# A change to a kernel

A Trainium2 kernel in raw Bass. Each change is traced through the code before it is run; then its result is given, and at the end why.

## The inputs

From the reference program:

~~~python
kernel_name = 'mk_flamingo_gated_d1_seqx_r4_3d1105'
~~~

The reference program's inputs, by name, type and shape:

~~~text
x: float32 [2, 512, 1024]
ctx_4096: float32 [2, 1024, 1024]
g_xattn: float32 [1]
g_ffn: float32 [1]
L0_xattn_x1_scale: float32 [1]
L0_xattn_x1_zp: float32 [1]
L0_xattn_x2_scale: float32 [1]
L0_xattn_x2_zp: float32 [1]
L0_ffn_W_gate: float32 [1024, 8]
L0_ffn_b_gate: float32 [8]
L0_ffn_W_e: float32 [8, 1024, 1024]
L0_ffn_b_e: float32 [8, 1024]
~~~

## The kernel

This version passes the check below. Parts that the changes do not touch are left out, as marked.

~~~python
import concourse.bass as bass
from concourse import mybir
from contextlib import ExitStack
def flamingo_gated_moe(nc, x, ctx_kv, g_xattn, g_ffn, x1_scale, x1_zp, x2_scale, x2_zp,
                       W_gate, b_gate, W_e, b_e, out):
    f32, f32r, bf16, f16 = mybir.dt.float32, mybir.dt.float32r, mybir.dt.bfloat16, mybir.dt.float16
    i32, u32, u8 = mybir.dt.int32, mybir.dt.uint32, mybir.dt.uint8
    ALU, ACT = mybir.AluOpType, mybir.ActivationFunctionType
    AX = mybir.AxisListType
    P = 128
    B, S, D = x.shape
    E = W_e.shape[0]
    KT = D // P
    NT = B * S // P
    TPB = S // P
# ... lines 16 to 28 stand in the diff
    ctx_t = ctx_kv.rearrange("b (k p) d -> (b k) p d", p=P)
    w_t = W_e.rearrange("e (k p) h -> p e k h", p=P)
    y_dram = nc.dram_tensor("y_scratch", (NT * P, D), f32, kind="Internal").ap()
    y_t = y_dram.rearrange("(n p) d -> n p d", p=P)
    ctx = ExitStack()
    with ctx:
        def sb(name, shape, dt):
            return ctx.enter_context(nc.sbuf_tensor(name, shape, dt))
        def sem(name):
            return ctx.enter_context(nc.semaphore(name))
        KB = 1024
        arena = sb("arena", [P, 200 * KB], u8)
        base = nc.sbuf_base - 200 * KB
        def at(name, shape, dt, off):
            return nc.alloc_sbuf_tensor_at(name, shape, dt, offset=base + off)
        WHI, WLO, STG, YT, GB, RES, BIA = 0, 64 * KB, 128 * KB, 160 * KB, 176 * KB, 184 * KB, 192 * KB
        w_hi = at("w_hi", [P, 2 * WSZ], f32r, WHI)
        w_lo = at("w_lo", [P, 2 * WSZ], f32r, WLO)
        stage = at("stage", [P, KT, D], f32, STG)
        yT_hi = [at(f"yT_hi{q}", [P, KT, P], f32r, YT + 4 * KB * q) for q in range(2)]
        yT_lo = [at(f"yT_lo{q}", [P, KT, P], f32r, YT + 8 * KB + 4 * KB * q) for q in range(2)]
        y_rows = [at(f"y_rows{q}", [P, D], f32, GB + 4 * KB * q) for q in range(2)]
# ... lines 51 to 58 stand in the diff
        y = [at(f"y{q}", [P, D], f32, GB + 4 * KB * q) for q in range(2)]
        CB = 6
        corr = stage[:, CB:CB + B, :]
        u8x = sb("u8x", [P, 2, D], u8)
        u8c = at("u8c", [P, 2, D], u8, RES + 4 * KB)
        ident_b = sb("ident_b", [P, P], bf16)
# ... lines 65 to 80 stand in the diff
        INV1, INV2, D1, D2, C1, C1D1, C1D2, C1KDD, C2, TX, TF, TMP = range(12)
# ... lines 82 to 106 stand in the diff
        tab = sb("tab", [P, 3 * NS + E + 1], i32)
        NEED, WOFF, NXT, BAS = 0, NS, 2 * NS, 3 * NS
# ... lines 109 to 111 left out
        sidx = sb("sidx", [P, 2], u32)
        ps = [ctx.enter_context(nc.psum_tensor(f"ps{i}", [P, HB * 512], f32)) for i in range(2)]
# ... lines 114 to 120 stand in the diff
        s_ctx = [sem(f"ctx_landed{i}") for i in range(CB)]
        s_w = [sem(f"w_landed{c}") for c in range(NCH)]
        s_bias = [sem(f"bias_landed{q}") for q in range(2)]
# ... lines 124 to 126 left out
        s_drv = sem("params_derived")
        s_v = sem("dve_step")
# ... lines 129 to 135 stand in the diff
        s_uc = sem("ctx_quantised")
        s_q2 = sem("q2_ready")
        s_att = sem("attn_in_psum")
# ... lines 139 to 150 stand in the diff
        s_oh = sem("onehots_ready")
        s_R = sem("slot_matrix_ready")
        s_idx_ps = sem("indices_in_psum")
        s_idx = sem("indices_ready")
# ... lines 155 to 160 stand in the diff
        s_eh = sem("slot_yT_hi_ready")
        s_el = sem("slot_yT_lo_ready")
# ... lines 163 to 176 left out
        def entry(eng, field, slot, hi):
            return eng.value_load(tab[0:1, bass.ds(slot + field, 1)], min_val=0, max_val=hi)
        def settle(eng):
# ... lines 180 to 188 stand in the diff
                sp.dma_start(stage[:, k % CB, :], ctx_t[k]).then_inc(s_ctx[k % CB], 16)
            def load_x(i):
                sp.dma_start(xt[:, i, :], x_t[i]).then_inc(s_x[i], 16)
            for i in range(TPB):
                load_x(i)
# ... lines 194 to 217 stand in the diff
                with sp.If(n > 1):
                    sp.wait_ge(s_post, entry(sp, BAS - 1, n, MAX_SLOTS))
                    settle(sp)
                    for q in range(2):
                        with sp.If((n & 1) == q):
                            sp.dma_start(bias[:, q * D:(q + 1) * D],
                                         b_e[bass.ds(n, 1), :].rearrange("a d -> (a d)").partition_broadcast(P)
                                         ).then_inc(s_bias[q], 16)
# ... lines 226 to 228 left out
        def _(pool):
            pool.memset(ident_b[:, :], 0.0)
            pool.memset(ident_f[:, :], 0.0)
            pool.memset(ones_b[:, :], 1.0)
# ... lines 233 to 245 stand in the diff
                               base=0, pattern=[[-1, P]], channel_multiplier=1)
            pool.affine_select(out=ident_f[:, :], in_=ident_f[:, :], compare_op=ALU.not_equal, fill=1.0,
                               base=0, pattern=[[-1, P]], channel_multiplier=1)
            pool.affine_select(out=before[:, :], in_=before[:, :], compare_op=ALU.is_gt, fill=0.0,
                               base=0, pattern=[[1, P]], channel_multiplier=-1)
            pool.affine_select(out=tri[:, :, :], in_=tri[:, :, :], compare_op=ALU.is_gt, fill=0.0,
                               base=0, pattern=[[1, E + 1], [-1, E]], channel_multiplier=0).then_inc(s_const, 1)
            pool.sem_inc(s_resf, 2)
            def centre_ctx(k):
                pool.wait_ge(s_uc, k + 1)
# ... lines 256 to 282 stand in the diff
                settle(pool)
                pool.indirect_dma_start(out=y_rows[q][:, :], out_offset=None, in_=y_dram[:, :],
                                        in_offset=bass.IndirectOffsetOnAxis(ap=gidx[:, q:q + 1], axis=0)
# ... lines 286 to 300 stand in the diff
                                        out_offset=bass.IndirectOffsetOnAxis(ap=sidx[:, q:q + 1], axis=0),
                                        in_=res[q][:, :], in_offset=None, compute_op=ALU.add).then_inc(s_sc, 16)
                pool.wait_ge(s_sc, slot * 16 + 16)
# ... lines 304 to 313 stand in the diff
            def quantise_ctx(k):
                act.wait_ge(s_ctx[k % CB], 16 * (k // CB + 1))
                if k >= 2:
# ... lines 317 to 337 stand in the diff
                               bias=dv(C1KDD)).then_inc(s_corr, 1)
# ... lines 339 to 355 stand in the diff
                    act.wait_ge(s_small, i + 1)
# ... lines 357 to 413 stand in the diff
            act.wait_ge(s_tp, 1)
            evacuate_hi(0, 0)
            act.wait_ge(s_oi, 16 * NT)
            def step(slot, q, turn):
                act.wait_ge(s_tp, slot + 2)
                act.wait_ge(s_mm, slot + 1)
                evacuate_hi(slot + 1, 1 - q)
                nxt = entry(act, NXT, slot, E - 1)
                with act.If(nxt > 0):
                    dst = act.snap((nxt & 1) * WSZ)
                    for c in range(NCH):
                        act.wait_ge(s_w[c], nxt * 16 + 16)
# ... lines 426 to 431 left out
        def _(dve):
            n_steps = [0]
            def link(ins):
                n_steps[0] += 1
                ins.then_inc(s_v, 1)
                dve.wait_ge(s_v, n_steps[0])
            dve.sem_inc(s_free, 2)
            dve.wait_ge(s_par, 16 * 7)
# ... lines 440 to 446 left out
            dve.tensor_scalar(dv(C1D1), dv(C1), dv(D1), None, ALU.mult)
            link(dve.tensor_scalar(dv(C1D2), dv(C1), dv(D2), None, ALU.mult))
# ... lines 449 to 477 stand in the diff
            def x_new(i):
                dve.wait_ge(s_att, i + 2 + i // TPB)
                dve.wait_ge(s_xc, i + 1)
# ... lines 481 to 560 stand in the diff
            s7 = sc26[:, :, 0:E - 1]
            link(dve.tensor_tensor(s7, slot_no, ends, ALU.is_ge))
            link(dve.tensor_reduce(sv[:, 0, :], s7, axis=AX.X, op=ALU.add))
            link(dve.tensor_tensor(s7, slot_no, starts, ALU.is_equal))
            link(dve.tensor_tensor(s7, s7, iota_f[:, 1:E].unsqueeze(1).to_broadcast([P, NS, E - 1]), ALU.mult))
            link(dve.tensor_reduce(sv[:, 1, :], s7, axis=AX.X, op=ALU.add))
# ... lines 567 to 573 stand in the diff
            dve.wait_ge(s_idx_ps, 1)
            link(dve.tensor_copy(sv[:, 4, :], ps_s[:, 0:NS]))
            link(dve.scalar_tensor_tensor(sv[:, 5, :], sv[:, 4, :], -1.0, sv[:, 4, :], ALU.mult, ALU.max))
            dve.tensor_scalar(idx[:, :], sv[:, 5, :], 1.0, -1.0, ALU.max, ALU.add)
            dve.tensor_scalar(weight[:, :], ps_s[:, 0:NS], 0.0, dv(C2), ALU.is_lt, ALU.mult).then_inc(s_idx, 1)
            dve.wait_ge(s_idx, 1)
            dve.wait_ge(s_tab, 1)
# ... lines 581 to 586 stand in the diff
            def step(slot, q, turn):
                dve.wait_ge(s_eh, slot + 2)
                evacuate_lo(1 - q)
# ... lines 590 to 605 stand in the diff
                dve.tensor_tensor(res[q][:, :], ps[q][:, :], bias[:, bass.ds(woff >> 3, D)], ALU.add).then_inc(s_free, 1)
                dve.wait_ge(s_free, slot + 3)
                dve.tensor_scalar(res[q][:, :], res[q][:, :], 0.0, weight[:, bass.ds(slot, 1)],
                                  ALU.max, ALU.mult).then_inc(s_post, 1)
            slots(dve, step)
        @block.tensor
        def _(pe):
            pe.wait_ge(s_const, 1)
            def transpose_q1(i):
                pe.wait_ge(s_q1, i + 1)
                if i >= 1:
                    pe.wait_ge(s_qe, i)
                for k in range(KT):
                    last = pe.transpose(ps_q[:, k, :], q1[:, i % 2, k * P:(k + 1) * P], ident_b[:, :])
                last.then_inc(s_qt, 1)
# ... lines 621 to 630 left out
            def attention(i):
# ... lines 632 to 635 left out
                if i >= 2 and u != TPB + 3:
                    pe.wait_ge(s_xn, i - 1 if i != TPB else TPB)
# ... lines 638 to 641 left out
                last.then_inc(s_att, 1)
            def transpose_y(i):
                pe.wait_ge(s_y, i + 1)
                if i >= 1:
                    pe.wait_ge(s_ye, i)
                for k in range(KT):
# ... lines 648 to 692 stand in the diff
                for k in range(KT):
                    last = pe.transpose(ps_y[:, k, :], y_rows[q][:, k * P:(k + 1) * P], ident_f[:, :])
                last.then_inc(s_tp, 1)
            pe.wait_ge(s_tab, 1)
            pe.wait_ge(s_idx_ps, 1)
            pe.sem_inc(s_mm, 1)
            pe.wait_ge(s_g[0], 16)
            transpose_slot(0)
            def step(slot, q, turn):
# ... lines 702 to 708 stand in the diff
                    for lhs, w in ((yT_hi, w_hi), (yT_hi, w_lo), (yT_lo, w_hi)):
                        for h in range(HB):
                            last = pe.matmul(ps[q][:, h * 512:(h + 1) * 512], lhs[q][:, k, :],
# ... lines 712 to 714 left out
                last.then_inc(s_mm, 1)
# ... lines 716 to 737 left out
~~~

## The check

Each version is built for the chip and then run in the instruction-level simulator with its race detector on. The run must end, and the outputs must be finite and agree with the reference within bounds. A version can fail by a data race, a semaphore race, a deadlock, NaN or inf, wrong values, a read of memory that it has not written, or a refusal by the build. The simulator fills memory that was never written with NaN and refuses most reads of bytes that still belong to an earlier tile.

## Change 1, to the kernel above

~~~diff
--- before.py
+++ after.py
@@ -16,13 +16,14 @@
     HB = D // 512
     TOPK = 2
     MAX_SLOTS = (TOPK * NT * P - E) // P + E
-    NS = MAX_SLOTS + 3
+    NS = MAX_SLOTS + 4
     QMID = 128.0
     EPS = 1e-5
     WSZ = KT * D
     NCH = 4
     CK = KT // NCH
     CW = WSZ // NCH
+    NLO = NCH - 1
     x_t = x.rearrange("b (n p) d -> (b n) p d", p=P)
     out_rows = out.rearrange("b s d -> (b s) d")
     out_t = out.rearrange("b (n p) d -> (b n) p d", p=P)
@@ -51,8 +52,8 @@
         res = [at(f"res{q}", [P, D], f32, RES + 4 * KB * q) for q in range(2)]
         bias = at("bias", [P, 2 * D], f32, BIA)
         xt = at("xt", [P, NT, D], f32, WHI + 32 * KB)
-        onehot = [at(f"onehot{i}", [P, E, P], bf16, WHI + 32 * KB + 4 * KB * i) for i in range(NT)]
-        q1T = at("q1T", [P, NT, KT, P], bf16, WHI + 16 * KB)
+        q1T = at("q1T", [P, NT, KT, P], bf16, WLO)
+        onehot = [at(f"onehot{i}", [P, P, E], bf16, WLO + 2 * KB * i) for i in range(NT)]
         q2 = at("q2", [P, B * KT, D], bf16, WLO + 32 * KB)
         q1 = at("q1", [P, 2, D], bf16, RES)
         yT = [at(f"yT{q}", [P, KT, P], f32, YT + 4 * KB * q) for q in range(2)]
@@ -65,16 +66,15 @@
         ident_f = sb("ident_f", [P, P], f32)
         ones_b = at("ones_b", [P, P], bf16, YT + 8 * KB)
         before = at("before", [P, P], bf16, YT + 8 * KB + 256)
-        iota_f = at("iota_f", [P, P], f32, YT + 8 * KB + 512)
-        iota_b = at("iota_b", [P, P], bf16, YT + 9 * KB)
+        iota_f = at("iota_f", [P, 32], f32, YT + 8 * KB + 512)
         wg = at("wg", [P, KT, E], f32, YT + 10 * KB)
         tri = at("tri", [P, E + 1, E], f32, YT + 10 * KB + 256)
-        R = at("R", [P, NT, E, NS], f16, YT + 11 * KB)
-        cmp = at("cmp", [P, NT, E, NS], f16, RES + 0)
+        iota_pe = at("iota_pe", [P, P, E], bf16, WLO + 16 * KB)
+        iota_se = at("iota_se", [P, NS, NT, E], f16, WLO + 18 * KB)
+        cmp = at("cmp", [P, NS, NT, E], f16, WLO + 22 * KB)
+        R = at("R", [P, NS, NT, E], f16, WLO + 26 * KB)
         tok1 = sb("tok1", [P, NT], f32)
-        tok1m2 = sb("tok1m2", [P, NT], f32)
         back = sb("back", [P, NT], f32)
-        backm = sb("backm", [P, NT], f32)
         par = sb("par", [P, 6], f32)
         bg = sb("bg", [P, E], f32)
         drv = sb("drv", [P, 16], f32)
@@ -82,25 +82,26 @@
         def dv(c):
             return drv[:, c:c + 1]
         eps = sb("eps", [P, 1], f32)
-        st = sb("st", [P, 2, 2, 6], f32)
+        st = sb("st", [P, 2, HB, 6], f32)
         mv = sb("mv", [P, 2, NT, 2], f32)
-        lnv = sb("lnv", [P, 2, NT, 8], f32)
-        VE, STD, RST, T1, T2, NA, BB, AA = range(8)
+        lnv = sb("lnv", [P, 2, 6, NT], f32)
+        STD, RST, T1, T2, AA, BB = range(6)
         rsum = sb("rsum", [P, NT], f32)
-        lg = sb("lg", [P, E], f32)
-        pw = at("pw", [P, 4, E, E], f32, RES + 6 * KB)
-        rank = sb("rank", [P, E], f32)
-        sel = sb("sel", [P, NT, E], bf16)
-        run = sb("run", [P, NT + 1, E], bf16)
-        sgn = sb("sgn", [P, NT, E], f32)
-        pos = sb("pos", [P, E], f32)
-        pH = sb("pH", [P, NT, E], f32)
-        pHi = sb("pHi", [P, E], u8)
+        lg = sb("lg", [P, TPB, E], f32)
+        pw = at("pw", [P, 4, TPB, E, E], bf16, WLO + 30 * KB)
+        rank = sb("rank", [P, TPB, E], f32)
+        sel = sb("sel", [P, NT + 1, E], bf16)
+        flip = sb("flip", [P, TPB, E], f32)
+        sgn = sb("sgn", [P, NT, E], f16)
+        nback = sb("nback", [P, TPB, E], f32)
+        pos = sb("pos", [P, TPB, E], f32)
+        pH = sb("pH", [P, NT, E], u8)
         pL = sb("pL", [P, NT, E], bf16)
         cnt = sb("cnt", [P, 6, 9], f32)
         cnt8 = sb("cnt8", [P, E], u8)
         tri9 = sb("tri9", [P, E + 1, E], f32)
         sid = sb("sid", [P, NT, E], f32)
+        sid_h = sb("sid_h", [P, NT, E], f16)
         sc26 = at("sc26", [P, NS, E], f32, RES + 7 * KB)
         sv = at("sv", [P, 6, NS], f32, RES + 5 * KB)
         svi = sb("svi", [P, NS], u8)
@@ -114,7 +115,7 @@
         ps_q = ctx.enter_context(nc.psum_tensor("ps_q", [P, KT, P], bf16))
         ps_y = ctx.enter_context(nc.psum_tensor("ps_y", [P, KT, P], f32))
         ps_s = ctx.enter_context(nc.psum_tensor("ps_s", [P, 512], f32))
-        RS_C, GT_C, CU_C, TO_C = 0, 8, 16, 24
+        RS_C, GT_C, CU_C = 0, NT, NT + NT * E
         s_par = sem("params_landed")
         s_wg = sem("gate_landed")
         s_x = [sem(f"x_landed{i}") for i in range(NT)]
@@ -129,7 +130,6 @@
         s_var = [sem("var1_ready"), sem("var2_ready")]
         s_std = [sem("std1_ready"), sem("std2_ready")]
         s_ab = [sem("scale1_ready"), sem("scale2_ready")]
-        s_u = sem("x_quantised")
         s_q1 = sem("q1_ready")
         s_qt = sem("q1T_in_psum")
         s_qe = sem("q1T_ready")
@@ -139,12 +139,13 @@
         s_small = sem("small_in_psum")
         s_sread = sem("small_read")
         s_corr = sem("corr_ready")
-        s_xr = sem("x_plus_rowsum")
         s_xc = sem("x_plus_corr")
         s_xn = sem("x_new_ready")
         s_y = sem("y_ready")
+        s_oa = sem("x_new_with_rowsum")
+        s_rs = sem("rowsums_ready")
         s_oi = sem("x_new_stored")
-        s_ys = sem("y_stored")
+        s_ys = [sem(f"y_stored{q}") for q in range(2)]
         s_yt = sem("yT_in_psum")
         s_ye = sem("yT_ready")
         s_sel = sem("selection_ready")
@@ -155,6 +156,7 @@
         s_tab = sem("schedule_ready")
         s_hi = sem("w_hi_done")
         s_lo = sem("w_lo_done")
+        s_lop = sem("w_lo_last_done")
         s_pool = sem("pool_step")
         s_g = [sem(f"gathered{q}") for q in range(2)]
         s_tp = sem("slot_yT_in_psum")
@@ -180,9 +182,6 @@
             eng.sem_inc(s_settled, 1)
         @block.sync
         def _(sp):
-            for c, src in enumerate((x1_scale, x1_zp, x2_scale, x2_zp, g_xattn, g_ffn)):
-                sp.dma_start(par[:, c:c + 1], src.partition_broadcast(P)).then_inc(s_par, 16)
-            sp.dma_start(bg[:, :], b_gate.partition_broadcast(P)).then_inc(s_par, 16)
             def load_ctx(k):
                 if k >= CB:
                     sp.wait_ge(s_uc, k - CB + 1)
@@ -194,24 +193,35 @@
                 load_ctx(i)
             for k in range(TPB, KT):
                 load_ctx(k)
-            sp.dma_start(wg[:, :, :], W_gate.rearrange("(k p) e -> p k e", p=P)).then_inc(s_wg, 16)
             for i in range(TPB):
                 load_x(TPB + i)
                 load_ctx(KT + i)
+            sp.dma_start(wg[:, :, :], W_gate.rearrange("(k p) e -> p k e", p=P)).then_inc(s_wg, 16)
             for k in range(KT + TPB, 2 * KT):
                 load_ctx(k)
+            def store_x_new(i):
+                sp.wait_ge(s_oa, i + 1)
+                sp.dma_start(out_t[i], xt[:, i, :]).then_inc(s_oi, 16)
             sp.wait_ge(s_uc, B * KT)
-            for c in range(NCH):
-                if c == NCH - 1:
-                    sp.wait_ge(s_xc, NT)
+            for c in range(NLO):
                 sp.dma_start(stage[:, CK * c:CK * (c + 1), :], w_t[:, 0, CK * c:CK * (c + 1), :]).then_inc(s_w[c], 16)
             for e in range(2):
                 sp.dma_start(bias[:, e * D:(e + 1) * D], b_e[e].partition_broadcast(P)).then_inc(s_bias[e], 16)
-            sp.wait_ge(s_tab, 1)
+            for i in range(TPB):
+                store_x_new(i)
+            sp.wait_ge(s_xc, NT)
+            sp.dma_start(stage[:, CK * NLO:, :], w_t[:, 0, CK * NLO:, :]).then_inc(s_w[NLO], 16)
+            for i in range(TPB, NT):
+                store_x_new(i)
+            sp.wait_ge(s_g[1], 16)
             with sp.Fori(1, E) as n:
                 for c in range(NCH):
                     sp.wait_ge(s_hi, n * NCH - NCH + c + 1)
-                    sp.wait_ge(s_lo, n * NCH - NCH + c + 1)
+                    settle(sp)
+                    if c < NLO:
+                        sp.wait_ge(s_lo, n * NLO - NLO + c + 1)
+                    else:
+                        sp.wait_ge(s_lop, n)
                     sp.dma_start(stage[:, CK * c:CK * (c + 1), :],
                                  w_t[:, bass.ds(n, 1), CK * c:CK * (c + 1), :].rearrange("p e k h -> p (e k) h")
                                  ).then_inc(s_w[c], 16)
@@ -233,13 +243,13 @@
             pool.memset(before[:, :], 1.0)
             pool.memset(tri[:, :, :], 1.0)
             pool.memset(eps[:, :], EPS)
-            pool.memset(run[:, 0, :], 0.0)
-            pool.iota(iota_f[:, :], [[1, P]], base=0, channel_multiplier=0, allow_small_or_imprecise_dtypes=True)
-            pool.iota(iota_b[:, :], [[1, P]], base=0, channel_multiplier=0, allow_small_or_imprecise_dtypes=True)
+            pool.memset(sel[:, NT, :], 0.0)
+            pool.iota(iota_f[:, :], [[1, 32]], base=0, channel_multiplier=0, allow_small_or_imprecise_dtypes=True)
             pool.iota(tok1[:, :], [[P, NT]], base=1, channel_multiplier=1, allow_small_or_imprecise_dtypes=True)
-            pool.iota(tok1m2[:, :], [[-2 * P, NT]], base=-2, channel_multiplier=-2, allow_small_or_imprecise_dtypes=True)
-            pool.iota(back[:, :], [[-P, NT]], base=NT * P - 1, channel_multiplier=-1, allow_small_or_imprecise_dtypes=True)
-            pool.iota(backm[:, :], [[P, NT]], base=1 - NT * P, channel_multiplier=1,
+            pool.iota(back[:, :], [[-P, NT]], base=NT * P - 1, channel_multiplier=-1,
+                      allow_small_or_imprecise_dtypes=True)
+            pool.iota(iota_pe[:, :, :], [[1, P], [0, E]], base=0, channel_multiplier=0, allow_small_or_imprecise_dtypes=True)
+            pool.iota(iota_se[:, :, :, :], [[1, NS], [0, NT * E]], base=0, channel_multiplier=0,
                       allow_small_or_imprecise_dtypes=True).then_inc(s_cstep, 1)
             pool.wait_ge(s_cstep, 1)
             pool.affine_select(out=ident_b[:, :], in_=ident_b[:, :], compare_op=ALU.not_equal, fill=1.0,
@@ -256,27 +266,27 @@
                 pool.tensor_scalar(q2[:, k, :], u8c[:, k % 2, :], 1.0, -QMID, ALU.mult, ALU.add).then_inc(s_q2, 1)
             def add_corr(i):
                 pool.wait_ge(s_corr, i // TPB + 1)
-                pool.wait_ge(s_xr, i + 1)
+                if i in (0, TPB):
+                    pool.wait_ge(s_q1, i + TPB)
                 pool.tensor_tensor(xt[:, i, :], xt[:, i, :], corr[:, i // TPB, :], ALU.add).then_inc(s_xc, 1)
-            def split_lo(c):
-                pool.wait_ge(s_hi, c + 1)
-                pool.tensor_tensor(w_lo[:, c * CW:(c + 1) * CW], stage[:, CK * c:CK * (c + 1), :].rearrange("p k h -> p (k h)"),
-                                   w_hi[:, c * CW:(c + 1) * CW].bitcast(f32), ALU.subtract).then_inc(s_lo, 1)
-            for k in range(KT):
+            def add_rowsum(i):
+                if i % TPB == 0:
+                    pool.wait_ge(s_rs, i // TPB + 1)
+                pool.wait_ge(s_y, i + 1)
+                pool.tensor_scalar(xt[:, i, :], xt[:, i, :], 1.0, rsum[:, i:i + 1], ALU.mult, ALU.add).then_inc(s_oa, 1)
+            for k in range(KT + 1):
                 centre_ctx(k)
             add_corr(0)
-            for i in range(NT + 3):
-                if i < TPB:
+            centre_ctx(KT + 1)
+            for i in range(1, NT):
+                add_corr(i)
+                if i <= 3:
                     centre_ctx(KT + 2 * i)
                     centre_ctx(KT + 2 * i + 1)
-                if i + 1 < NT:
-                    add_corr(i + 1)
-                if i == NT:
-                    split_lo(0)
-                if i == NT + 1:
-                    split_lo(1)
-            split_lo(2)
-            split_lo(3)
+                if i >= TPB:
+                    add_rowsum(i - TPB)
+            for i in range(NT - TPB, NT):
+                add_rowsum(i)
             def gather(slot, q, step):
                 pool.tensor_copy(gidx[:, q:q + 1], idx[:, bass.ds(slot, 1)]).then_inc(s_pool, 1)
                 pool.wait_ge(s_pool, step)
@@ -286,15 +296,26 @@
                                         ).then_inc(s_g[q], 16)
             pool.wait_ge(s_idx, 1)
             pool.wait_ge(s_tab, 1)
-            pool.wait_ge(s_ys, 16 * NT)
+            for q in range(2):
+                pool.wait_ge(s_ys[q], 16 * NT // 2)
             pool.wait_ge(s_oi, 16 * NT)
             for q in range(2):
                 gather(q, q, q + 1)
+            def split_lo_last(chunk_no, dst):
+                pool.wait_ge(s_hi, chunk_no)
+                pool.tensor_tensor(w_lo[:, dst], stage[:, CK * NLO:, :].rearrange("p k h -> p (k h)"),
+                                   w_hi[:, dst].bitcast(f32), ALU.subtract).then_inc(s_lop, 1)
+            split_lo_last(NCH, slice(NLO * CW, NCH * CW))
+            pool.wait_ge(s_tp, 1)
+            gather(2, 0, 3)
             def step(slot, q, turn):
-                pool.wait_ge(s_tp, slot + 1)
-                gather(slot + 2, q, slot * 2 + 3)
+                pool.wait_ge(s_tp, slot + 2)
+                gather(slot + 3, 1 - q, slot * 2 + 4)
+                nxt = entry(pool, NXT, slot, E - 1)
+                with pool.If(nxt > 0):
+                    split_lo_last(nxt * NCH + NCH, bass.ds((nxt & 1) * WSZ + NLO * CW, CW))
                 pool.tensor_copy(sidx[:, q:q + 1], idx[:, bass.ds(slot, 1)]).then_inc(s_pool, 1)
-                pool.wait_ge(s_pool, slot * 2 + 4)
+                pool.wait_ge(s_pool, slot * 2 + 5)
                 pool.wait_ge(s_post, slot + 1)
                 settle(pool)
                 pool.indirect_dma_start(out=out_rows[:, :],
@@ -304,10 +325,13 @@
                 pool.sem_inc(s_resf, 1)
             n = slots(pool, step)
             pool.wait_ge(s_sc, n * 16)
-            pool.wait_ge(s_g[0], ((n + 3) >> 1) * 16)
-            pool.wait_ge(s_g[1], ((n + 2) >> 1) * 16)
+            pool.wait_ge(s_g[0], ((n + 4) >> 1) * 16)
+            pool.wait_ge(s_g[1], ((n + 3) >> 1) * 16)
         @block.scalar
         def _(act):
+            for c, src in enumerate((x1_scale, x1_zp, x2_scale, x2_zp, g_xattn, g_ffn)):
+                act.dma_start(par[:, c:c + 1], src.partition_broadcast(P)).then_inc(s_par, 16)
+            act.dma_start(bg[:, :], b_gate.partition_broadcast(P)).then_inc(s_par, 16)
             act.wait_ge(s_par, 16 * 7)
             act.activation(drv[:, TX:TF + 1], par[:, 4:6], ACT.Tanh).then_inc(s_tanh, 1)
             act.wait_ge(s_drv, 1)
@@ -317,21 +341,13 @@
                     act.wait_ge(s_q2, k - 1)
                 act.activation(u8c[:, k % 2, :], stage[:, k % CB, :], ACT.Identity, scale=dv(INV2),
                                bias=par[:, 3:4]).then_inc(s_uc, 1)
-            def std(which, i):
-                act.wait_ge(s_var[which], i + 1)
-                act.activation(lnv[:, which, i, STD:STD + 1], lnv[:, which, i, VE:VE + 1], ACT.Sqrt).then_inc(s_std[which], 1)
-            def quantise_x(i):
-                act.wait_ge(s_ab[0], i + 1)
-                if i >= 2:
-                    act.wait_ge(s_q1, i - 1)
-                act.activation(u8x[:, i % 2, :], xt[:, i, :], ACT.Identity, scale=lnv[:, 0, i, AA:AA + 1],
-                               bias=lnv[:, 0, i, BB:BB + 1]).then_inc(s_u, 1)
+            def std(which, i, n, count):
+                act.wait_ge(s_var[which], count)
+                act.activation(lnv[:, which, STD, i:i + n], mv[:, which, i:i + n, 1], ACT.Sqrt,
+                               bias=eps[:, :]).then_inc(s_std[which], 1)
             def keep_q1T(i):
                 act.wait_ge(s_qt, i + 1)
                 act.activation(q1T[:, i, :, :], ps_q[:, :, :], ACT.Copy).then_inc(s_qe, 1)
-            def add_rowsum(i):
-                act.wait_ge(s_sread, i + 1)
-                act.activation(xt[:, i, :], xt[:, i, :], ACT.Identity, bias=rsum[:, i:i + 1]).then_inc(s_xr, 1)
             def make_corr(b):
                 act.wait_ge(s_att, b * (TPB + 1) + 1)
                 act.activation(corr[:, b, :], ps[(b * (TPB + 1)) % 2][:, :], ACT.Identity, scale=dv(C1D1),
@@ -339,17 +355,12 @@
             def normalise(i):
                 act.wait_ge(s_ab[1], i + 1)
                 if i >= 2:
-                    act.wait_ge(s_ys, 16 * (i - 1))
+                    act.wait_ge(s_ys[i % 2], 16 * (i // 2))
                     act.wait_ge(s_yt, i - 1)
-                act.activation(y[i % 2][:, :], xt[:, i, :], ACT.Identity, scale=lnv[:, 1, i, AA:AA + 1],
-                               bias=lnv[:, 1, i, BB:BB + 1]).then_inc(s_y, 1)
-                if i >= 1:
-                    act.wait_ge(s_oi, 16 * i)
-                    act.wait_ge(s_ys, 16 * i)
-                act.wait_ge(s_xn, i + 1)
-                act.dma_start(out_t[i], xt[:, i, :]).then_inc(s_oi, 16)
+                act.activation(y[i % 2][:, :], xt[:, i, :], ACT.Identity, scale=lnv[:, 1, AA, i:i + 1],
+                               bias=lnv[:, 1, BB, i:i + 1]).then_inc(s_y, 1)
                 act.wait_ge(s_y, i + 1)
-                act.dma_start(y_t[i], y[i % 2][:, :]).then_inc(s_ys, 16)
+                act.dma_start(y_t[i], y[i % 2][:, :]).then_inc(s_ys[i % 2], 16)
             def keep_yT(i):
                 act.wait_ge(s_yt, i + 1)
                 if i >= 2:
@@ -357,57 +368,47 @@
                 act.activation(yT[i % 2][:, :, :], ps_y[:, :, :], ACT.Copy).then_inc(s_ye, 1)
             def split_hi0(c):
                 act.wait_ge(s_w[c], 16)
-                if c == NCH // 2:
-                    act.wait_ge(s_att, NT + B)
                 act.activation(w_hi[:, c * CW:(c + 1) * CW], stage[:, CK * c:CK * (c + 1), :].rearrange("p k h -> p (k h)"),
                                ACT.Copy).then_inc(s_hi, 1)
             quantise_ctx(0)
-            std(0, 0)
             quantise_ctx(1)
-            quantise_x(0)
-            std(0, 1)
+            std(0, 0, 2, 1)
             quantise_ctx(2)
-            quantise_x(1)
-            std(0, 2)
             quantise_ctx(3)
-            quantise_x(2)
-            std(0, 3)
+            keep_q1T(0)
+            std(0, 2, 2, 2)
             quantise_ctx(4)
-            keep_q1T(0)
+            keep_q1T(1)
             quantise_ctx(5)
-            quantise_x(3)
-            keep_q1T(1)
+            keep_q1T(2)
             quantise_ctx(6)
-            keep_q1T(2)
+            keep_q1T(3)
             quantise_ctx(7)
-            keep_q1T(3)
-            add_rowsum(0)
+            std(0, 4, 2, 3)
+            quantise_ctx(KT)
             make_corr(0)
-            for i in range(NT + 2):
-                if i < TPB:
-                    quantise_ctx(KT + 2 * i)
-                    quantise_ctx(KT + 2 * i + 1)
+            quantise_ctx(KT + 1)
+            for i in range(NT + 1):
                 if i == TPB:
                     make_corr(1)
                 if i < NT:
-                    std(1, i)
-                if i < TPB:
-                    std(0, i + TPB)
-                if i + 1 < NT:
-                    add_rowsum(i + 1)
-                if 1 <= i <= NT:
+                    std(1, i, 1, i + 1)
+                if i == 0:
+                    std(0, 6, 2, 4)
+                if 1 <= i:
                     keep_yT(i - 1)
                 if i < NT:
                     normalise(i)
-                if i < TPB:
-                    quantise_x(i + TPB)
-                if 2 <= i < NT - 2:
-                    keep_q1T(i + 2)
-                if i == NT:
+                if i <= 1:
+                    keep_q1T(TPB + 2 * i)
+                    keep_q1T(TPB + 2 * i + 1)
+                if i <= 2:
+                    quantise_ctx(KT + 2 * i + 2)
+                    quantise_ctx(KT + 2 * i + 3)
+                if i == NT - 1:
                     split_hi0(0)
-                    split_hi0(1)
-            split_hi0(2)
-            split_hi0(3)
+            for c in range(1, NCH):
+                split_hi0(c)
             def evacuate_hi(slot, q):
                 act.activation(yT_hi[q][:, :, :], ps_y[:, :, :], ACT.Copy).then_inc(s_eh, 1)
             act.wait_ge(s_tab, 1)
@@ -449,29 +450,36 @@
             dve.tensor_scalar(dv(C1KDD), dv(C1D1), dv(D2), float(D), ALU.mult, ALU.mult).then_inc(s_drv, 1)
             dve.wait_ge(s_drv, 1)
             dve.wait_ge(s_const, 1)
-            def ln(which, i, c):
-                return lnv[:, which, i, c:c + 1]
-            def stats(which, i):
+            def stats(which, i, n_ready):
                 for h in range(HB):
                     last = dve.bn_stats(st[:, which, h, :], xt[:, i, h * 512:(h + 1) * 512])
                 link(last)
-                link(dve.bn_aggr(mv[:, which, i, :], st[:, which, :, :].rearrange("p a b -> p (a b)")))
-                dve.tensor_scalar(ln(which, i, VE), mv[:, which, i, 1:2], EPS, None, ALU.add).then_inc(s_var[which], 1)
-            def scales(which, i):
-                dve.wait_ge(s_var[which], i + 1)
-                dve.wait_ge(s_std[which], i + 1)
-                link(dve.reciprocal(ln(which, i, RST), ln(which, i, STD)))
-                link(dve.tensor_scalar(ln(which, i, T1), ln(which, i, RST), ln(which, i, RST), ln(which, i, VE), ALU.mult, ALU.mult))
-                link(dve.tensor_scalar(ln(which, i, T2), ln(which, i, T1), 0.5, -1.5, ALU.mult, ALU.add))
+                last = dve.bn_aggr(mv[:, which, i, :], st[:, which, :, :].rearrange("p a b -> p (a b)"))
+                if n_ready:
+                    last.then_inc(s_var[which], 1)
+                    dve.wait_ge(s_var[which], n_ready)
+                else:
+                    link(last)
+            def scales(which, i, n, count):
+                v = lambda c: lnv[:, which, c, i:i + n]
+                mean, var = mv[:, which, i:i + n, 0], mv[:, which, i:i + n, 1]
+                dve.wait_ge(s_std[which], count)
+                link(dve.reciprocal(v(RST), v(STD)))
+                link(dve.scalar_tensor_tensor(v(T1), var, eps[:, :], v(RST), ALU.add, ALU.mult))
+                link(dve.scalar_tensor_tensor(v(T2), v(T1), -0.5, v(RST), ALU.mult, ALU.mult))
                 if which == 0:
-                    link(dve.tensor_scalar(ln(which, i, NA), ln(which, i, T2), ln(which, i, RST), dv(INV1), ALU.mult, ALU.mult))
-                    dve.tensor_scalar(ln(which, i, BB), mv[:, which, i, 0:1], ln(which, i, NA), par[:, 1:2], ALU.mult, ALU.add)
+                    link(dve.scalar_tensor_tensor(v(T1), v(T2), 1.5, v(RST), ALU.add, ALU.mult))
+                    link(dve.tensor_scalar(v(AA), v(T1), dv(INV1), None, ALU.mult))
+                    link(dve.scalar_tensor_tensor(v(T2), mean, -1.0, v(AA), ALU.mult, ALU.mult))
+                    last = dve.tensor_scalar(v(BB), v(T2), par[:, 1:2], None, ALU.add)
                 else:
-                    link(dve.tensor_scalar(ln(which, i, NA), ln(which, i, T2), ln(which, i, RST), None, ALU.mult))
-                    dve.tensor_scalar(ln(which, i, BB), mv[:, which, i, 0:1], ln(which, i, NA), None, ALU.mult)
-                dve.tensor_scalar(ln(which, i, AA), ln(which, i, NA), -1.0, None, ALU.mult).then_inc(s_ab[which], 1)
-            def centre_x(i):
-                dve.wait_ge(s_u, i + 1)
+                    link(dve.scalar_tensor_tensor(v(AA), v(T2), 1.5, v(RST), ALU.add, ALU.mult))
+                    last = dve.scalar_tensor_tensor(v(BB), mean, -1.0, v(AA), ALU.mult, ALU.mult)
+                last.then_inc(s_ab[which], 1)
+                dve.wait_ge(s_ab[which], count)
+            def quantise_x(i):
+                link(dve.tensor_scalar(u8x[:, i % 2, :], xt[:, i, :], lnv[:, 0, AA, i:i + 1], lnv[:, 0, BB, i:i + 1],
+                                       ALU.mult, ALU.add))
                 if i >= 2:
                     dve.wait_ge(s_qt, i - 1)
                 dve.tensor_scalar(q1[:, i % 2, :], u8x[:, i % 2, :], 1.0, -QMID, ALU.mult, ALU.add).then_inc(s_q1, 1)
@@ -481,80 +489,92 @@
                 dve.scalar_tensor_tensor(xt[:, i, :], ps[(i + 1 + i // TPB) % 2][:, :], dv(C1), xt[:, i, :],
                                          ALU.mult, ALU.add).then_inc(s_xn, 1)
                 dve.wait_ge(s_xn, i + 1)
-            def select(i):
-                link(dve.tensor_tensor(lg[:, :], ps_s[:, GT_C:GT_C + E], bg[:, :], ALU.add))
-                other = lg[:, :].unsqueeze(1).to_broadcast([P, E, E])
-                own = lg[:, :].unsqueeze(2).to_broadcast([P, E, E])
+            def read_rowsums(b):
+                r = slice(b * TPB, (b + 1) * TPB)
+                dve.tensor_scalar(rsum[:, r], ps_s[:, RS_C + b * TPB:RS_C + (b + 1) * TPB], dv(C1D2), None,
+                                  ALU.mult).then_inc(s_rs, 1)
+            def select(b):
+                r = slice(b * TPB, (b + 1) * TPB)
+                g0 = GT_C + b * TPB * E
+                dve.tensor_tensor(lg[:, :, :], ps_s[:, g0:g0 + TPB * E].rearrange("p (i e) -> p i e", e=E),
+                                  bg[:, :].unsqueeze(1).to_broadcast([P, TPB, E]), ALU.add).then_inc(s_sread, 1)
+                dve.wait_ge(s_sread, 2 * b + 2)
+                other = lg[:, :, :].unsqueeze(2).to_broadcast([P, TPB, E, E])
+                own = lg[:, :, :].unsqueeze(3).to_broadcast([P, TPB, E, E])
+                first = tri[:, 0:E, :].unsqueeze(1).to_broadcast([P, TPB, E, E])
+                link(dve.tensor_tensor(pw[:, 1], other, own, ALU.is_equal))
                 dve.tensor_tensor(pw[:, 0], other, own, ALU.is_gt)
-                link(dve.tensor_tensor(pw[:, 1], other, own, ALU.is_equal))
-                link(dve.tensor_tensor(pw[:, 2], pw[:, 1], tri[:, 0:E, :], ALU.mult))
+                link(dve.tensor_tensor(pw[:, 2], pw[:, 1], first, ALU.mult))
                 link(dve.tensor_tensor(pw[:, 3], pw[:, 2], pw[:, 0], ALU.add))
-                link(dve.tensor_reduce(rank[:, :], pw[:, 3], axis=AX.X, op=ALU.add))
-                link(dve.tensor_scalar(sel[:, i, :], rank[:, :], float(TOPK), None, ALU.is_lt))
-                dve.tensor_tensor(run[:, i + 1, :], run[:, i, :], sel[:, i, :], ALU.add)
-                dve.tensor_scalar(sgn[:, i, :], sel[:, i, :], tok1m2[:, i:i + 1], tok1[:, i:i + 1],
-                                  ALU.mult, ALU.add).then_inc(s_sel, 1)
-                dve.wait_ge(s_sel, i + 1)
-            def positions(i):
-                link(dve.scalar_tensor_tensor(pos[:, :], sel[:, i, :], backm[:, i:i + 1], ps_s[:, CU_C:CU_C + E],
-                                              ALU.mult, ALU.add))
-                link(dve.tensor_scalar(pos[:, :], pos[:, :], back[:, i:i + 1], None, ALU.add))
-                link(dve.tensor_scalar(pHi[:, :], pos[:, :], 1.0 / P, -0.498, ALU.mult, ALU.add))
-                link(dve.tensor_copy(pH[:, i, :], pHi[:, :]))
-                link(dve.scalar_tensor_tensor(pL[:, i, :], pH[:, i, :], -float(P), pos[:, :], ALU.mult, ALU.add))
-                dve.wait_ge(s_oi, 16 * (i + 1))
-                dve.wait_ge(s_y, i + 1)
-                dve.tensor_tensor(onehot[i][:, :, :], pL[:, i, :].unsqueeze(2).to_broadcast([P, E, P]),
-                                  iota_b[:, :].unsqueeze(1).to_broadcast([P, E, P]), ALU.is_equal).then_inc(s_oh, 1)
-            def small(i):
-                dve.wait_ge(s_small, i + 2)
-                if i + 1 < NT:
-                    link(dve.tensor_scalar(rsum[:, i + 1:i + 2], ps_s[:, RS_C:RS_C + 1], dv(C1D2), None, ALU.mult))
-                if 2 <= i < NT + 2:
-                    select(i - 2)
-                if i >= 3:
-                    positions(i - 3)
-                if i < NT + 2:
-                    dve.nop().then_inc(s_sread, 1)
-            for i in range(TPB):
-                dve.wait_ge(s_x[i], 16)
-                stats(0, i)
-                if i >= 1:
-                    scales(0, i - 1)
-                if i >= 2:
-                    centre_x(i - 2)
-            scales(0, TPB - 1)
-            centre_x(TPB - 2)
-            centre_x(TPB - 1)
-            small(-1)
-            for i in range(NT + 3):
-                if i < NT:
-                    x_new(i)
-                    stats(1, i)
-                if i < TPB:
-                    dve.wait_ge(s_x[i + TPB], 16)
-                    stats(0, i + TPB)
-                small(i)
-                if i < NT:
-                    scales(1, i)
-                if i < TPB:
-                    scales(0, i + TPB)
-                if 1 <= i <= TPB:
-                    centre_x(i + TPB - 1)
+                link(dve.tensor_reduce(rank[:, :, :], pw[:, 3], axis=AX.X, op=ALU.add))
+                dve.tensor_scalar(sel[:, r, :], rank[:, :, :], float(TOPK), None, ALU.is_lt).then_inc(s_sel, 1)
+                dve.wait_ge(s_sel, b + 1)
+                link(dve.tensor_scalar(flip[:, :, :], sel[:, r, :], -2.0, 1.0, ALU.mult, ALU.add))
+                dve.tensor_tensor(sgn[:, r, :], flip[:, :, :], tok1[:, r].unsqueeze(2).to_broadcast([P, TPB, E]), ALU.mult)
+                link(dve.scalar_tensor_tensor(nback[:, :, :], rank[:, :, :], float(TOPK),
+                                              back[:, r].unsqueeze(2).to_broadcast([P, TPB, E]), ALU.is_ge, ALU.mult))
+            def positions(b):
+                r = slice(b * TPB, (b + 1) * TPB)
+                c0 = CU_C + b * TPB * E
+                link(dve.tensor_tensor(pos[:, :, :], nback[:, :, :],
+                                       ps_s[:, c0:c0 + TPB * E].rearrange("p (i e) -> p i e", e=E), ALU.add))
+                link(dve.tensor_scalar(pH[:, r, :], pos[:, :, :], 1.0 / P, -0.498, ALU.mult, ALU.add))
+                link(dve.scalar_tensor_tensor(pL[:, r, :], pH[:, r, :], -float(P), pos[:, :, :], ALU.mult, ALU.add))
+            def make_onehots(b):
+                for i in range(b * TPB, (b + 1) * TPB):
+                    dve.tensor_tensor(onehot[i][:, :, :], pL[:, i, :].unsqueeze(1).to_broadcast([P, P, E]),
+                                      iota_pe[:, :, :], ALU.is_equal).then_inc(s_oh, 1)
+            for i in range(0, TPB + 2, 2):
+                for j in (i, i + 1):
+                    dve.wait_ge(s_x[j], 16)
+                    stats(0, j, i // 2 + 1 if j > i else 0)
+                scales(0, i, 2, i // 2 + 1)
+                quantise_x(i)
+                quantise_x(i + 1)
+            for i in range(NT):
+                x_new(i)
+                stats(1, i, i + 1)
+                if i == 0:
+                    for j in (NT - 2, NT - 1):
+                        dve.wait_ge(s_x[j], 16)
+                        stats(0, j, NT // 2 if j == NT - 1 else 0)
+                if i == TPB - 1:
+                    dve.wait_ge(s_small, TPB)
+                    read_rowsums(0)
+                    dve.wait_ge(s_rs, 1)
+                    dve.sem_inc(s_sread, 1)
+                scales(1, i, 1, i + 1)
+                if i == 0:
+                    scales(0, NT - 2, 2, NT // 2)
+                    quantise_x(NT - 2)
+                if i == 1:
+                    quantise_x(NT - 1)
+                if i == TPB + 1:
+                    dve.wait_ge(s_small, TPB + 2)
+                    select(0)
+            dve.wait_ge(s_small, NT)
+            read_rowsums(1)
+            positions(0)
+            dve.wait_ge(s_rs, 2)
+            dve.sem_inc(s_sread, 1)
+            make_onehots(0)
+            dve.wait_ge(s_small, NT + 2)
+            select(1)
+            dve.wait_ge(s_small, NT + 3)
+            positions(1)
+            make_onehots(1)
             count, base_ = cnt[:, 0, 0:E], cnt[:, 1, :]
-            link(dve.tensor_scalar(cnt8[:, :], ps_s[:, TO_C:TO_C + E], 1.0 / P, 0.494, ALU.mult, ALU.add))
+            link(dve.tensor_scalar(cnt8[:, :], ps_s[:, CU_C + NT * E:CU_C + (NT + 1) * E], 1.0 / P, 0.494, ALU.mult, ALU.add))
             link(dve.tensor_scalar(count, cnt8[:, :], 1.0, None, ALU.max))
             link(dve.tensor_tensor(tri9[:, :, :], tri[:, :, :], count.unsqueeze(1).to_broadcast([P, E + 1, E]), ALU.mult))
             link(dve.tensor_reduce(base_, tri9[:, :, :], axis=AX.X, op=ALU.add))
             link(dve.tensor_tensor(sid[:, :, :], pH[:, :, :], count.unsqueeze(1).to_broadcast([P, NT, E]), ALU.is_ge))
             link(dve.scalar_tensor_tensor(sid[:, :, :], sid[:, :, :], 1000.0, pH[:, :, :], ALU.mult, ALU.add))
-            link(dve.tensor_tensor(sid[:, :, :], sid[:, :, :], base_[:, 0:E].unsqueeze(1).to_broadcast([P, NT, E]), ALU.add))
-            te = NT * E
-            flat = lambda a: a.rearrange("p i e -> p (i e)").unsqueeze(2).to_broadcast([P, te, NS])
-            link(dve.tensor_tensor(cmp.ap().rearrange("p i e s -> p (i e) s"), flat(sid[:, :, :]),
-                                   iota_f[:, 0:NS].unsqueeze(1).to_broadcast([P, te, NS]), ALU.is_equal))
-            dve.tensor_tensor(R.ap().rearrange("p i e s -> p (i e) s"), cmp.ap().rearrange("p i e s -> p (i e) s"),
-                              flat(sgn[:, :, :]), ALU.mult).then_inc(s_R, 1)
+            link(dve.tensor_tensor(sid_h[:, :, :], sid[:, :, :], base_[:, 0:E].unsqueeze(1).to_broadcast([P, NT, E]), ALU.add))
+            per_slot = lambda a: a.rearrange("p i e -> p (i e)").unsqueeze(1).to_broadcast([P, NS, NT * E])
+            merged = lambda a: a.ap().rearrange("p s i e -> p s (i e)")
+            link(dve.tensor_tensor(merged(cmp), per_slot(sid_h[:, :, :]), merged(iota_se), ALU.is_equal))
+            dve.tensor_tensor(merged(R), merged(cmp), per_slot(sgn[:, :, :]), ALU.mult).then_inc(s_R, 1)
             slot_no = iota_f[:, 0:NS].unsqueeze(2).to_broadcast([P, NS, E - 1])
             ends = base_[:, 1:E].unsqueeze(1).to_broadcast([P, NS, E - 1])
             starts = base_[:, 0:E - 1].unsqueeze(1).to_broadcast([P, NS, E - 1])
@@ -567,7 +587,7 @@
             link(dve.tensor_scalar(svi[:, :], sv[:, 0, :], 0.5, -0.25, ALU.mult, ALU.add))
             link(dve.tensor_copy(sv[:, 2, :], svi[:, :]))
             link(dve.scalar_tensor_tensor(sv[:, 3, :], sv[:, 2, :], -2.0, sv[:, 0, :], ALU.mult, ALU.add))
-            dve.tensor_scalar(tab[:, NEED:NEED + NS], sv[:, 0, :], float(NCH), float(NCH), ALU.mult, ALU.add)
+            dve.tensor_scalar(tab[:, NEED:NEED + NS], sv[:, 0, :], 1.0, None, ALU.add)
             dve.tensor_scalar(tab[:, WOFF:WOFF + NS], sv[:, 3, :], float(WSZ), None, ALU.mult)
             dve.tensor_copy(tab[:, NXT:NXT + NS], sv[:, 1, :])
             dve.tensor_copy(tab[:, BAS:BAS + E + 1], base_).then_inc(s_tab, 1)
@@ -581,6 +601,12 @@
             def evacuate_lo(q):
                 dve.tensor_tensor(yT_lo[q][:, :, :], ps_y[:, :, :], yT_hi[q][:, :, :].bitcast(f32),
                                   ALU.subtract).then_inc(s_el, 1)
+            def split_lo(c, chunk_no, dst):
+                dve.wait_ge(s_hi, chunk_no)
+                dve.tensor_tensor(w_lo[:, dst], stage[:, CK * c:CK * (c + 1), :].rearrange("p k h -> p (k h)"),
+                                  w_hi[:, dst].bitcast(f32), ALU.subtract).then_inc(s_lo, 1)
+            for c in range(NLO):
+                split_lo(c, c + 1, slice(c * CW, (c + 1) * CW))
             dve.wait_ge(s_eh, 1)
             evacuate_lo(0)
             dve.wait_ge(s_oi, 16 * NT)
@@ -590,16 +616,13 @@
                 nxt = entry(dve, NXT, slot, E - 1)
                 with dve.If(nxt > 0):
                     dst = dve.snap((nxt & 1) * WSZ)
-                    for c in range(NCH):
-                        dve.wait_ge(s_hi, nxt * NCH + c + 1)
-                        dve.tensor_tensor(w_lo[:, bass.ds(dst + c * CW, CW)],
-                                          stage[:, CK * c:CK * (c + 1), :].rearrange("p k h -> p (k h)"),
-                                          w_hi[:, bass.ds(dst + c * CW, CW)].bitcast(f32), ALU.subtract).then_inc(s_lo, 1)
+                    for c in range(NLO):
+                        split_lo(c, nxt * NCH + c + 1, bass.ds(dst + c * CW, CW))
                 woff = entry(dve, WOFF, slot, WSZ)
-                need = entry(dve, NEED, slot, NCH * E)
+                expert1 = entry(dve, NEED, slot, E)
                 for b in range(2):
                     with dve.If(woff == b * WSZ):
-                        dve.wait_ge(s_bias[b], ((need + NCH) >> 3) * 16)
+                        dve.wait_ge(s_bias[b], ((expert1 + 1) >> 1) * 16)
                         settle(dve)
                 dve.wait_ge(s_mm, slot + 2)
                 dve.wait_ge(s_resf, slot + 1)
@@ -648,45 +671,51 @@
                     last = pe.transpose(ps_y[:, k, :], y[i % 2][:, k * P:(k + 1) * P], ident_f[:, :])
                 last.then_inc(s_yt, 1)
             def small(i):
-                if i >= 0:
-                    pe.wait_ge(s_sread, i + 1)
-                if i + 1 < NT:
-                    pe.wait_ge(s_qe, i + 2)
+                for group, reads in ((TPB, 1), (TPB + 2, 2), (NT, 3), (NT + 2, 4)):
+                    if i == group:
+                        pe.wait_ge(s_sread, reads)
+                if i < NT:
                     for k in range(KT):
-                        last = pe.matmul(ps_s[:, RS_C:RS_C + 1], q1T[:, i + 1, k, :], ones_b[:, 0:1],
+                        last = pe.matmul(ps_s[:, RS_C + i:RS_C + i + 1], q1T[:, i, k, :], ones_b[:, 0:1],
                                          start=(k == 0), stop=(k == KT - 1))
                 if 2 <= i < NT + 2:
                     pe.wait_ge(s_ye, i - 1)
+                    g = GT_C + (i - 2) * E
                     for k in range(KT):
-                        last = pe.matmul(ps_s[:, GT_C:GT_C + E], yT[i % 2][:, k, :], wg[:, k, :],
+                        last = pe.matmul(ps_s[:, g:g + E], yT[i % 2][:, k, :], wg[:, k, :],
                                          start=(k == 0), stop=(k == KT - 1))
-                if i >= 3:
-                    pe.wait_ge(s_sel, i - 2)
-                    pe.matmul(ps_s[:, CU_C:CU_C + E], before[:, :], sel[:, i - 3, :], start=True, stop=False)
-                    last = pe.matmul(ps_s[:, CU_C:CU_C + E], ones_b[:, :], run[:, i - 3, :], start=False, stop=True)
-                if i == NT + 2:
-                    last = pe.matmul(ps_s[:, TO_C:TO_C + E], ones_b[:, :], run[:, NT, :], start=True, stop=True)
+                if i in (NT - 1, NT + 2):
+                    b = 0 if i < NT else 1
+                    first, end = b * TPB, TPB if b == 0 else NT + 1
+                    pe.wait_ge(s_sel, b + 1)
+                    cols = lambda a: ps_s[:, CU_C + a * E:CU_C + end * E].rearrange("p (i e) -> p i e", e=E)
+                    pe.matmul(cols(first), before[:, :], sel[:, first:end, :], start=True, stop=False)
+                    for j in range(min(end - 1, NT)):
+                        a = max(first, j + 1)
+                        last = pe.matmul(cols(a), ones_b[:, :], sel[:, j:j + 1, :].to_broadcast([P, end - a, E]),
+                                         start=False, stop=(j == min(end - 1, NT) - 1))
                 last.then_inc(s_small, 1)
             for i in range(TPB):
                 transpose_q1(i)
-            small(-1)
-            pe.wait_ge(s_wg, 16)
             column_sums(0)
             for i in range(NT + 3):
                 if i == TPB:
                     column_sums(1)
                 if i < NT:
                     attention(i)
+                if i == 2:
+                    pe.wait_ge(s_wg, 16)
                 small(i)
-                if 2 <= i < NT - 2:
-                    transpose_q1(i + 2)
+                if i <= 1:
+                    transpose_q1(TPB + 2 * i)
+                    transpose_q1(TPB + 2 * i + 1)
                 if 1 <= i <= NT:
                     transpose_y(i - 1)
             pe.wait_ge(s_R, 1)
             for i in range(NT):
                 pe.wait_ge(s_oh, i + 1)
                 for e in range(E):
-                    last = pe.matmul(ps_s[:, 0:NS], onehot[i][:, e, :], R[:, i, e, :],
+                    last = pe.matmul(ps_s[:, 0:NS], onehot[i][:, :, e], R[:, :, i, e],
                                      start=(i == 0 and e == 0), stop=(i == NT - 1 and e == E - 1))
             last.then_inc(s_idx_ps, 1)
             def transpose_slot(q):
@@ -702,7 +731,9 @@
                 pe.wait_ge(s_g[1 - q], turn * 16 + (16 if q == 0 else 32))
                 pe.wait_ge(s_el, slot + 1)
                 transpose_slot(1 - q)
-                pe.wait_ge(s_lo, entry(pe, NEED, slot, NCH * E))
+                expert1 = entry(pe, NEED, slot, E)
+                pe.wait_ge(s_lo, expert1 * NLO)
+                pe.wait_ge(s_lop, expert1)
                 woff = entry(pe, WOFF, slot, WSZ)
                 pe.wait_ge(s_free, slot + 1)
                 for k in range(KT):
~~~

### Trace

**Step 1. The diff, hunk by hunk.**
- Constants: `NS` becomes `MAX_SLOTS + 4`; `NLO = NCH - 1` is new.
- Layout: `q1T` and `onehot` move to WLO; `iota_pe`, `iota_se`, `cmp`, `R`, `pw` go to WLO+16..32 KB; `iota_f` shrinks.
- Scratch: `lnv`, `lg`, `rank`, `sel`, `sgn`, `pH`, `sid_h` are reshaped per batch.
- `ps_s` columns: RS 8 wide, GT and CU per tile.
- Semaphores: `s_u`, `s_xr` go; `s_oa`, `s_rs`, `s_lop` come; `s_ys` is split in two.
- SP: parameter loads move to ACT; x_new stores move to SP; expert prefetch waits on `s_lo` and `s_lop`.
- Pool: `add_rowsum` arrives, the last w_lo chunk stays, gathers run three slots ahead.
- ACT: std works in pairs, x quantisation leaves, `keep_q1T` is rescheduled.
- DVE: pairwise statistics for the first norm, `quantise_x`, batched select and positions, three w_lo chunks.
- PE: row sums per column, batched cumulative counts, `transpose_q1` rescheduled, slot waits changed.

**Step 2. Does the new layout fit?** `tri` is [P, E+1, E] and `cnt` has 9 columns, which suggests E=8; `ps_s` and RES sizes agree with D=1024, KT=8, and B=2, TPB=4, NT=8. MAX_SLOTS = 2040//128 + 8 = 23, so NS = 27. `q1T` is 8·8·128·2 = 16 KB at WLO, and `onehot[i]` is 2 KB on the bytes of `q1T[i]`. `iota_pe` is 2 KB at 16; `iota_se`, `cmp` and `R` are 27·64·2 = 3456 bytes each inside 4 KB; `pw` is 4·4·64·2 = 2 KB at 30. `q2` starts at 32 KB, so none of these overlaps it. `make_onehots(0)` follows `dve.wait_ge(s_small, NT)`, which comes after attention(7) on PE, and the Trainium skill's TensorE page says matmuls complete in program order. That line closes the reuse of `q1T`.

**Step 3. Are `ps_s` accesses by PE and DVE kept apart?** small(0..3) give `s_small` = 4; DVE reads row sums, then `s_sread` = 1, and small(4) waits for 1. small(5) gives 6; `select(0)` raises `s_sread` to 2, and small(6) waits for 2. small(7) gives 8; `positions(0)` is linked before `s_sread` = 3, and small(8) waits for 3. small(9) gives 10; `select(1)` makes 4, and small(10) waits for 4. The bank handover is sound.

**Step 4. Do the batched counts add up?** b=0: `before` over tiles 0..3, then j=0,1,2 into columns from j+1. b=1: first=4, end=9, j=0..7 with a = max(4, j+1); column 8 takes every tile, since a is never above 8, and `before` adds nothing there because `sel[:, NT, :]` is zero. Only the first matmul has `start=True`, so the bank's bits are cleared once, and the later ones add. Values are right.

**Step 5. The prologue order of ACT, DVE and PE.** PE runs `transpose_q1(0..3)`; each waits `pe.wait_ge(s_qe, i)` for i ≥ 1. ACT runs keep_q1T(0), (1), (2), (3) in its prologue, and DVE's quantise_x(2) waits `s_qt` ≥ 1. ACT's std(0,2,2,2) needs `s_var[0]` = 2, which DVE raises after tiles 0 and 1 without a wait on `s_qt`. std(0,4,2,3) needs `s_var[0]` = 3, after quantise_x(3), with `s_qt` ≥ 2. make_corr(0) needs the column sums, fed by Pool's centre_ctx(0..7). The prologue ends with `s_qe` = 4, `s_qt` = 4, `s_q1` = 6.

**Step 6. Loop trip i=0.** PE: attention(0), small(0), transpose_q1(4) (`s_q1` ≥ 5, `s_qe` ≥ 4), giving `s_qt` = 5; transpose_q1(5) waits for `s_qe` ≥ 5. ACT: std(1,0), std(0,6,2,4), no keep_yT since `if 1 <= i`, normalise(0), keep_q1T(4) makes `s_qe` = 5, PE goes on, keep_q1T(5) makes `s_qe` = 6. DVE: scales(1,0), scales(0,6), quantise_x(6) with `s_qt` ≥ 5. The trip finishes, because no keep_yT stands in front of the keep_q1T pair.

**Step 7. Loop trip i=1: can PE and ACT wait on each other?** PE order is:
- attention(1), small(1);
- `transpose_q1(TPB + 2 * i)`, tile 6: needs `s_q1` ≥ 7 and `s_qe` ≥ 6, both met, giving `s_qt` = 7;
- `transpose_q1(TPB + 2 * i + 1)`, tile 7: `pe.wait_ge(s_q1, i + 1)` needs 8, then `pe.wait_ge(s_qe, i)` needs 7;
- `transpose_y(0)`, which alone raises `s_yt` to 1.

ACT order in trip 1 is:
- quantise_ctx(10) and (11) at the tail of trip 0, then std(1,1,1,2);
- `if 1 <= i: keep_yT(i - 1)`, that is keep_yT(0), beginning `act.wait_ge(s_yt, i + 1)`, so `s_yt` ≥ 1;
- normalise(1);
- `keep_q1T(TPB + 2 * i)`, tile 6, which raises `s_qe` from 6 to 7.

PE cannot pass tile 7's wait until `s_qe` = 7, and so never reaches transpose_y(0). ACT cannot pass keep_yT(0) until `s_yt` = 1, and so never reaches keep_q1T(6).

**Step 8. Could anything else break the cycle?** `s_qe` is incremented only in `keep_q1T`, and six calls precede keep_yT(0): tiles 0..3 in the prologue, 4 and 5 in trip 0. `s_yt` is incremented only at the end of transpose_y, first called in PE trip 1 after the `if i <= 1` block. PE's pull-ahead concerns weight loads, and matmuls start in order, so transpose_y(0) does not overtake; ScalarE's queue is strict FIFO. The wait `if i >= 1: pe.wait_ge(s_qe, i)` is in unchanged printed code. The old schedule put one transpose_q1 in a trip from i=2, with each keep_q1T meeting it; the new pair exposes the wait between its two members. The circle holds on every schedule, with data irrelevant.

**Step 9. Remaining places, briefly.** Pool's add_corr(0) waits `s_q1` ≥ 4 before altering xt, which protects quantisation. The Newton steps in `scales` are algebraically the same as before. gather(slot+3) reaches column 25 of 27. In `w_lo`, `s_lo` counts three per expert and `s_lop` one, matching `expert1 * NLO`. An earlier race would have to come before the engines are stuck; `eps` is ordered for ACT through DVE's `s_const` wait and `s_var`, and nothing of that kind appeared.

**Step 10. Forecast.** The certain fault is the PE–ACT cycle in trip 1: tile 7's transpose waits for `s_qe` = 7 while keep_yT(0) waits for `s_yt` = 1. It comes before any output is complete. A build refusal over a new operand shape is the only rival, and the printed shapes give no ground for it. The run is expected to stop with the engines waiting for ever.

Verdict before the run: it deadlocks (chance of passing: 3 in 100).

### Result

The version deadlocked.

~~~text
DeadlockException: Deadlock detected!
simulate(): machine quiescent with 47 timeline(s) still parked — deadlock:
  core 0 I-1102: parked on SemWait { wait: SyncWait { sync_type: semaphore, id: 138, ant_name: Some("attn_in_psum"), wait_mode: sem_ge_imm, wait_value: Some(4), wait_reg: None }, receive_overhead_ns: 11 }
  core 0 I-129: parked on SemWait { wait: SyncWait { sync_type: semaphore, id: 136, ant_name: Some("ctx_quantised"), wait_mode: sem_ge_imm, wait_value: Some(16), wait_reg: None }, receive_overhead_ns: 0 }
  core 0 I-1782: parked on SemWait { wait: SyncWait { sync_type: semaphore, id: 135, ant_name: Some("q1T_ready"), wait_mode: sem_ge_imm, wait_value: Some(7), wait_reg: None }, receive_overhead_ns: 29 }
~~~

## Trying a fix

Step 7 found this circle. `q1T_ready` at 7 is PE's wait before tile 7's transpose; `attn_in_psum` at 4 is DVE in x_new(2), and `ctx_quantised` at 16 is SP, both starved behind it. The message is cut: three of 47 waits show. The repair needs transpose_y(0) ahead of tile 7's wait.

~~~diff
--- before.py
+++ after.py
@@ -707,9 +707,9 @@
                     pe.wait_ge(s_wg, 16)
                 small(i)
+                if 1 <= i <= NT:
+                    transpose_y(i - 1)
                 if i <= 1:
                     transpose_q1(TPB + 2 * i)
                     transpose_q1(TPB + 2 * i + 1)
-                if 1 <= i <= NT:
-                    transpose_y(i - 1)
             pe.wait_ge(s_R, 1)
             for i in range(NT):
~~~

In trip 1, transpose_y(0) needs only `s_y` = 1 from trip 0. It frees keep_yT(0), then ACT's keep_q1T(6) supplies `s_qe` = 7. Both engines now take y first and the q1 pair second; no other trip contains both, so no count changes. The risk is a later race or wrong value that the deadlock hid, in the new overlays, gathers or batched selection; a walk through their waits found none. Chance of passing: 82 in 100.

The patched version passed the check.

The pass confirms that putting `transpose_y(i - 1)` before the pair breaks the circle, and that this order needs nothing else; the patched version was not run on a chip. The patch cures the fault. It adds no wait and gives up no part of the change. Only trip 1 is reordered, and there tile 6's transpose also follows `transpose_y(0)`. The sentence before the patch, that the repair "needs transpose_y(0) ahead of tile 7's wait", is too strict: on ACT, `keep_q1T(6)` ahead of `keep_yT(0)` would break the circle as well, since tile 6's transpose needs nothing from `keep_yT(0)` (not run).

## Why change 1 failed

The deciding rule, from the code, is that each engine meets its waits in program order. In the first kernel each trip held at most one `transpose_q1(i + 2)`. Its `s_qe` need was met by an earlier `keep_q1T`: the prologue's for tile 4, then the previous trip's. A chip would hang too (not run): the Trainium skill's page on hangs names unsatisfiable semaphore waits as a cause.

The trace in hindsight. The forecast was right, and by the true cause: step 7, with step 8's check that no other increment exists, decides it.

Three statements in step 1 are false. "`lnv`, `lg`, `rank`, `sel`, `sgn`, `pH`, `sid_h` are reshaped per batch": of these only `lg` and `rank` gain a `TPB` dimension; `sid_h` is new. "std works in pairs" holds for the first norm; the second calls `std(1, i, 1, i + 1)`, one tile. "The last w_lo chunk stays" on Pool holds for expert 0 only; for later experts that chunk moves from DVE to Pool.

Step 5 on `make_corr(0)` rests partly on the left-out body of `column_sums`. Of step 9's places, the gathers and the `w_lo` counts were not reached by the failing run; the patched version's pass closes them for the simulator alone.

To carry over. Where a producer waits for its consumer, as the second of two transposes through one PSUM buffer does here, follow that wait to the consumer's increment, and check that no earlier wait of that consumer needs work that the producer issues only after its own wait.
